# A change to a kernel

A Trainium2 kernel in raw Bass. Each change is traced through the code before it is run; then its result is given, and at the end why.

## The inputs

From the reference program:

~~~python
kernel_name = 'mk_macaron_d2_jaxref_r8_fcd4b0'
~~~

The reference program's inputs, by name, type and shape:

~~~text
L0_attn_x: float32 [16, 256, 128]
L0_attn_Wq: float32 [256, 128]
L0_attn_bq: float32 [256]
L0_attn_Wk: float32 [256, 128]
L0_attn_bk: float32 [256]
L0_attn_Wv: float32 [128, 128]
L0_attn_bv: float32 [128]
L0_attn_Wo: float32 [128, 128]
L0_attn_bo: float32 [128]
L0_attn_head_norm_w: float32 [16, 8]
L0_attn_lq1: float32 [16, 8]
L0_attn_lk1: float32 [16, 8]
L0_attn_lq2: float32 [16, 8]
L0_attn_lk2: float32 [16, 8]
L0_ffn_router_w: float32 [8, 128]
L0_ffn_experts_bias: float32 [8]
L0_ffn_w1: float32 [8, 128, 256]
L0_ffn_w3: float32 [8, 128, 256]
L0_ffn_w2: float32 [8, 256, 128]
L0_ffn_sw1: float32 [1, 128, 256]
L0_ffn_sw3: float32 [1, 128, 256]
L0_ffn_sw2: float32 [1, 256, 128]
L1_attn_q_w: float32 [128, 128]
L1_attn_k_w: float32 [128, 128]
L1_attn_v_w: float32 [128, 128]
L1_attn_o_w: float32 [128, 128]
L1_attn_cs_w1: float32 [32, 128]
L1_attn_cs_b1: float32 [32]
L1_attn_cs_w2: float32 [16, 32]
L1_attn_cs_b2: float32 [16]
L1_attn_decay_params: float32 [16, 8]
L1_ffn_ln_gamma: float32 [128]
L1_ffn_ln_beta: float32 [128]
L1_ffn_fc1_q: int32 [128, 512]
L1_ffn_fc1_scales: float32 [1, 512]
L1_ffn_fc1_bias: float32 [512]
L1_ffn_fc2_q: int32 [512, 128]
L1_ffn_fc2_scales: float32 [4, 128]
L1_ffn_fc2_bias: float32 [128]
~~~

## The kernel

This version passes the check below. Parts that the changes do not touch are left out, as marked.

~~~python
from contextlib import ExitStack
import numpy as np
import concourse.bass as bass
from concourse import mybir
F32 = mybir.dt.float32
F32R = mybir.dt.float32r
F16 = mybir.dt.float16
BF16 = mybir.dt.bfloat16
I32 = mybir.dt.int32
ALU = mybir.AluOpType
ACT = mybir.ActivationFunctionType
AX = mybir.AxisListType
P = 128
TG = 4
GN = TG * P
LN_EPS = 1e-5
REGION = 4096 + 256
PAD = 16
# ... lines 19 to 27 left out
        self.engine, self.sem, self.n = engine, sem, 0
# ... lines 29 to 33 left out
class Names:
# ... lines 35 to 41 left out
    def sem(self, name):
        sem = self.nc.alloc_semaphore(f"{self.prefix}_{name}")
        self.sems.append(sem)
        return sem
    def sb(self, name, shape, dt):
        return self.ctx.enter_context(self.nc.sbuf_tensor(f"{self.prefix}_{name}", shape, dt))
    def ps(self, name, shape, dt):
        return self.ctx.enter_context(self.nc.psum_tensor(f"{self.prefix}_{name}", shape, dt))
# ... lines 50 to 56 left out
        self.engine, self.sem, self.per_round = engine, sem, per_round
    def begin(self, g):
        self.g, self.k = g, 0
    def __call__(self, instruction, apart=None):
# ... lines 61 to 69 left out
class ExpertWeights:
    def __init__(self, nc, ctx, w, tiles):
# ... lines 72 to 75 left out
        nm = Names(nc, ctx, "exp")
# ... lines 77 to 84 left out
        self.earlier = nm.sb("earlier", [P, P], F16)
# ... lines 86 to 96 left out
        self.rows = nm.sb("rows", [P, 2, tiles], I32)
        self.gap = nm.sb("gap", [P, tiles], F32)
        self.router = nm.sb("router", [P, E], F32)
        self.before = nm.sb("before", [P, P], F32)
        self.consts_in = nm.sem("consts_in")
        rows = E * REGION + P * PAD + P
# ... lines 103 to 107 left out
    def load_consts(self, sp):
        w, E = self.w, self.region.shape[1]
        sp.dma_start(self.router[:], w["router_T"]).then_inc(self.consts_in, 16)
        sp.dma_start(self.rbias[:], w["router_bias"].broadcast_to([P, E])).then_inc(self.consts_in, 16)
        sp.dma_start(self.before[:], w["earlier"]).then_inc(self.consts_in, 16)
        sp.dma_start(self.region[:], w["region"].broadcast_to([P, E])).then_inc(self.consts_in, 16)
        sp.dma_start(self.slot_row[:], w["slot_row"].broadcast_to([P, SLOTS])).then_inc(self.consts_in, 16)
# ... lines 115 to 117 left out
def sorted_moe(nc, tag, x, ident, neghalf, made, ew, first_layer, fetched_here, x_in=None, later=None, deq=None, ahead=0):
# ... lines 119 to 143 left out
    at = {item: i for i, item in enumerate(items)}
# ... lines 145 to 163 left out
    with ExitStack() as ctx:
        nm = Names(nc, ctx, tag)
# ... lines 166 to 176 left out
        xT, run, rows, gap = ew.xT, ew.run, ew.rows, ew.gap
# ... lines 178 to 288 left out
        def _(sp):
# ... lines 290 to 321 left out
        def _(pool):
# ... lines 323 to 369 left out
        def _(a):
# ... lines 371 to 459 left out
        def _(dve):
# ... lines 461 to 502 left out
            def place_rows(b):
# ... lines 504 to 508 left out
                with nc.allow_low_precision(reason="whole numbers below 2**24"):
                    nc.vector.tensor_reduce(rows[:, :, tiles], placed[:, :, 0:n], op=ALU.add, axis=AX.X).then_inc(rows_ready, 1)
# ... lines 511 to 582 left out
            def dequantize():
                q1, q2, s1, s2, cols = later.q1, later.q2, later.s1, later.s2, later.cols
                dve.wait_ge(later.ffn_in, later.FFN_LOADS)
# ... lines 586 to 592 left out
                nc.vector.tensor_scalar(later.bias2[:], later.bias2[:], 0.25, None, ALU.mult)
# ... lines 594 to 597 left out
            def keep_gT(s):
                dve.wait_ge(gT_in_psum, s + 1)
                if s >= 2:
                    dve.wait_ge(u_ready, at["slot", s - 2] + 1)
# ... lines 602 to 662 left out
            if first_layer:
# ... lines 664 to 666 left out
                nc.vector.tensor_copy(pad_words[:, :, P + 1], ew.pad_of[:, E + 2:E + 3].broadcast_to([P, PAD])).then_inc(zeroed, 1)
                nc.vector.tensor_copy(ew.earlier[:], ew.before[:])
                nc.vector.tensor_copy(ew.ident_h[:], ident[:])
# ... lines 670 to 678 left out
            for g in range(0 if ahead else NG + 3):
# ... lines 680 to 700 left out
                if first_layer and g == 1:
                    split_down(slice(E, NE))
                if first_layer and g == NG:
                    split_down(slice(0, E))
# ... lines 705 to 731 left out
        def _(pe):
# ... lines 733 to 741 left out
            def router_product(g):
                pe.wait_ge(xT_ready, g - ahead + 1)
                if g > ahead:
                    pe.wait_ge(rows_ready, sum(end <= g for _, end in BATCHES))
                for t in range(TG):
                    cols = slice(t * P, (t + 1) * P)
# ... lines 748 to 752 left out
            def ranks(b):
# ... lines 754 to 758 left out
                nc.tensor.matmul(c_ps[:, b % 2, 0:n + 1].rearrange(flat), ew.earlier[:], either[:, b, 0:n + 1].rearrange(flat),
                                 start=True, stop=False, skip_group_check=True)
                for d in range(1, n + 1):
                    last = nc.tensor.matmul(c_ps[:, b % 2, d:n + 1].rearrange(flat), ew.ones[:], either[:, b, 0:n + 1 - d].rearrange(flat),
                                            start=False, stop=(d == n), skip_group_check=True)
                last.then_inc(ranks_in_psum, 1)
            def shared_up(g):
                for c in range(NC):
                    n = g * NC + c
                    for which, ps, done in ((0, g_ps, s_g), (1, u_ps, s_u)):
                        if n >= 2:
                            pe.wait_ge(s_act if which == 0 else s_h, n - 1)
                        cols = slice(c * P, (c + 1) * P)
# ... lines 772 to 774 left out
            def shared_down(g):
# ... lines 776 to 778 left out
                for t in range(TG):
                    n = 0
                    cols = slice(t * P, (t + 1) * P)
# ... lines 782 to 800 left out
            def expert_up(s):
                e = experts[s]
                i = at["slot", s]
# ... lines 804 to 815 left out
            def half_up(k):
                i = at["shared", k]
                g, rows_of = k * J // TG, slice(k * SLOT % GN, k * SLOT % GN + SLOT)
# ... lines 819 to 833 left out
            def half_down(k):
                i = at["shared", k]
                pe.wait_ge(lo_ready, i + 1)
                bank_read(i)
                for j in range(J):
                    n = 0
                    for c in range(NC):
                        cols = slice(c * SLOT + j * P, c * SLOT + (j + 1) * P)
# ... lines 842 to 846 left out
            def expert_down(s):
                e = experts.pop(s)
                i = at["slot", s]
                pe.wait_ge(lo_ready, i + 1)
                bank_read(i)
                for j in range(J):
                    n = 0
                    for c in range(NC):
                        cols = slice(c * SLOT + j * P, c * SLOT + (j + 1) * P)
# ... lines 856 to 895 left out
            def bias_product():
                pe.wait_ge(w1_ready, 1)
                for c in range(deq.NC):
                    last = nc.tensor.matmul(b_ps[:, c:c + 1], w1[:, c * P:(c + 1) * P], later.cols[:, 1:2], start=True, stop=True)
# ... lines 900 to 927 left out
class DiffWeights:
    def __init__(self, nc, ctx, w):
        self.w = w
        nm = Names(nc, ctx, "later")
        D, QKV = w["wqkv"].shape
        HD = w["rope_cos"].shape[2]
# ... lines 934 to 938 left out
        self.rope_cos = nm.sb("rope_cos", [P, 2, HD], F32)
        self.rope_sin = nm.sb("rope_sin", [P, 2, HD], F32)
        self.causal = nm.sb("causal", [P, P], F32)
        self.lam_in = nm.sb("lam_in", [P, *w["lam"].shape], F32)
        self.diff_in = nm.sem("diff_in")
    def load(self, sp):
        w = self.w
        sp.dma_start(self.wqkv[:], w["wqkv"]).then_inc(self.diff_in, 16)
        sp.dma_start(self.qkv_bias[:], w["qkv_bias"].broadcast_to(self.qkv_bias.shape)).then_inc(self.diff_in, 16)
        sp.dma_start(self.diff_wo[:], w["wo_T"]).then_inc(self.diff_in, 16)
        sp.dma_start(self.wo_bias[:], w["wo_bias"].broadcast_to([P, P])).then_inc(self.diff_in, 16)
# ... lines 950 to 952 left out
        sp.dma_start(self.causal[:], w["causal"]).then_inc(self.diff_in, 16)
        sp.dma_start(self.lam_in[:], w["lam"].unsqueeze(0).broadcast_to(self.lam_in.shape)).then_inc(self.diff_in, 16)
    DIFF_LOADS = 9 * 16
class LastWeights:
# ... lines 957 to 960 left out
        nm = Names(nc, ctx, "last")
# ... lines 962 to 975 left out
    def load(self, sp):
        w = self.w
        sp.dma_start(self.q1[:], w["fc1_q"]).then_inc(self.ffn_in, 16)
        sp.dma_start(self.s1[:], w["fc1_scales"].broadcast_to(self.s1.shape)).then_inc(self.ffn_in, 16)
        sp.dma_start(self.q2[:], w["fc2_q"].rearrange("(c p) d -> p c d", p=P)).then_inc(self.ffn_in, 16)
        sp.dma_start(self.s2[:], w["fc2_scales"].unsqueeze(0).broadcast_to(self.s2.shape)).then_inc(self.ffn_in, 16)
        sp.dma_start(self.cols[:], w["ffn1_cols"]).then_inc(self.ffn_in, 16)
        sp.dma_start(self.bias2[:], w["fc2_bias"].broadcast_to([P, P])).then_inc(self.ffn_in, 16)
# ... lines 984 to 987 left out
        sp.dma_start(self.lin_rows[:], w["rows"]).then_inc(self.lin_in, 16)
# ... lines 989 to 991 left out
class Dequantized:
    def __init__(self, nc, ctx, later):
        F = later.q1.shape[1]
        nm = Names(nc, ctx, "deq")
# ... lines 996 to 1000 left out
        self.bias2 = later.bias2
# ... lines 1002 to 1004 left out
def quantized_ffn(nc, tag, x, ident, neghalf, made, w, out_tiles=None, stored=None, ew=None):
# ... lines 1006 to 1008 left out
    with ExitStack() as ctx:
        nm = Names(nc, ctx, tag)
# ... lines 1011 to 1052 left out
        def _(sp):
# ... lines 1054 to 1060 left out
            for g in range(NG):
                sp.wait_ge(z_added, g + 1)
                tiles = slice(g * TG, (g + 1) * TG)
# ... lines 1064 to 1066 left out
        def _(pool):
# ... lines 1068 to 1073 left out
            def add_bias(g):
                pool.wait_ge(x_kept, g + 1)
                xs = x[:, g * TG:(g + 1) * TG]
                nc.gpsimd.tensor_tensor(xs, xs, w.bias2[:].unsqueeze(1).broadcast_to([P, TG, P]),
# ... lines 1078 to 1091 left out
        def _(a):
# ... lines 1093 to 1119 left out
        def _(dve):
# ... lines 1121 to 1205 left out
        def _(pe):
            def transpose_h(g):
# ... lines 1208 to 1210 left out
                for t in range(TG):
                    last = nc.tensor.transpose(t_ps[:, t * P:(t + 1) * P], hn[:, t], ident[:, :])
# ... lines 1213 to 1222 left out
            def down(g):
# ... lines 1224 to 1226 left out
                if ew:
                    nc.tensor.matmul(z_ps[:, g % 2].rearrange("p (t d) -> p t d", d=P), w.share[:],
                                     w.bias2_parts[:].unsqueeze(1).broadcast_to([P, TG, P]), start=True, stop=False, skip_group_check=True)
                for t in range(TG):
                    cols = slice(t * P, (t + 1) * P)
                    for c in range(NC):
                        last = nc.tensor.matmul(z_ps[:, g % 2, cols], y[:, g % 2, c, cols], w.w2[:, c],
                                                start=(c == 0 and not ew), stop=(c == NC - 1), skip_group_check=True)
# ... lines 1235 to 1244 left out
def diff_attention(nc, tag, x, ident, neghalf, made, later, ew, routed):
    HEADS, HD = 16, 8
    MAPS = 2 * HEADS
    CH = MAPS // 4
    S = 2 * P
    NB = (x.shape[1] - TG) // 2
    STEPS = 24
    HALF = 12
    LAG = 4
    RING = 6
    PAIRS = STEPS // 2
    QKV = 3 * MAPS * HD - MAPS * HD // 2
    QK = MAPS * HD
    PARTS = ((0, QK), (QK, QKV))
# ... lines 1259 to 1264 stand in the diff
        nm = Names(nc, ctx, tag)
        qkv_bias, wo_bias, head_w, lam_in = later.qkv_bias, later.wo_bias, later.head_w, later.lam_in
        rope_cos, rope_sin = later.rope_cos, later.rope_sin
# ... lines 1268 to 1276 stand in the diff
        stats = nm.sb("stats", [P, 2, 6], F32)
        mv = nm.sb("mv", [P, 2, 2], F32)
        var = nm.sb("var", [P, 2], F32)
        rstd = nm.sb("rstd", [P, 2], F32)
        xn = nm.sb("xn", [P, 2, P], F32)
        xT_hi = nm.sb("xT_hi", [P, S], F32R)
        xT_lo = nm.sb("xT_lo", [P, S], F32R)
        bias_rows = nm.sb("bias_rows", [2 * LO, QKV], F32R)
        wo_rows = nm.sb("wo_rows", [2 * LO, P], F32R)
        two_ones = nm.sb("two_ones", [2 * LO, P], F32R)
        v_new = nm.sb("v_new", [P, 2, HEADS, HD], F32)
        v = nm.sb("v", [P, 2, 2, HEADS, PACK], F32)
        by_cos = nm.sb("by_cos", [P, 2, 2 * MAPS, HD], F32)
        by_sin = nm.sb("by_sin", [P, 2, 2 * MAPS, HD], F32)
        rot = by_cos
        q_pack = nm.sb("q_pack", [P, 2, 2, MAPS, PACK], F16)
        k_pack = nm.sb("k_pack", [P, 2, MAPS, PACK], F16)
        qT = nm.sb("qT", [P, 2, CH, S], F16)
        qmT = nm.sb("qmT", [P, 2, CH, S], F16)
        kT = nm.sb("kT", [P, 2, CH, S], F16)
# ... lines 1297 to 1299 left out
        weighted = nm.sb("weighted", [P, 2, 2, HEADS // 2, 2, HD], F32)
        o = nm.sb("o", [P, 2, HEADS, HD], F32)
        osq = nm.sb("osq", [P, 2, HEADS, HD], F32)
        ms = nm.sb("ms", [P, 2, HEADS], F32)
        rms = nm.sb("rms", [P, 2, HEADS], F32)
        on = osq
        onT = nm.sb("onT", [P, S], F32)
        s_ps = nm.ps("s_ps", [P, 2, 512], F32)
# ... lines 1308 to 1336 left out
        packs_ready = nm.sem("packs_ready")
# ... lines 1338 to 1358 left out
        s_ready = nm.sem("s_ready")
# ... lines 1360 to 1362 left out
        st_ready = nm.sem("st_ready")
# ... lines 1364 to 1421 left out
        def _(sp):
            def turn(A, B, C, D, par):
# ... lines 1424 to 1435 left out
        def _(pool):
            def scale_of(b):
                pool.wait_ge(var_ready, b + 1)
                nc.gpsimd.tensor_tensor(rstd[:], var[:], neghalf[:, 0:2], ALU.pow).then_inc(rstd_ready, 1)
            def rms_of(b, half, j):
                if j == 0:
                    pool.wait_ge(ms_ready, b * 2 + half + 1)
                heads = slice(8 * half, 8 * half + 8)
                nc.gpsimd.tensor_tensor(rms[:, j, heads], ms[:, j, heads], neghalf[:, 0:8], ALU.pow).then_inc(rms_ready, 1)
            def keep_v(b, par):
                new = v_new[:].rearrange("p j h d -> p (j h) d")
                to = v[:, par].rearrange("p j h w -> p (j h) w")
                nc.gpsimd.tensor_copy(to[:, :, HD + 1:2 * HD + 1], new)
                nc.gpsimd.tensor_tensor(v[:, par, :, :, 0:HD], v_new[:],
                                        branch[:].unsqueeze(1).unsqueeze(3).broadcast_to([P, 2, HEADS, HD]), ALU.mult).then_inc(v_ready, 1)
            scale_of(0)
            pool.wait_ge(packs_ready, 3)
            nc.gpsimd.memset(v[:, :, :, :, HD:HD + 1].rearrange("p a b c d -> p (a b c) d"), 1.0).then_inc(packs_ready, 1)
            nc.gpsimd.memset(k_pack[:, :, :, 3 * HD:3 * HD + 1].rearrange("p a b c -> p (a b) c"), 1.0).then_inc(packs_ready, 1)
            def scatter(g, i):
                if i == 0:
                    pool.wait_ge(rows_ready, g + 1)
                    pool.wait_ge(n_lo, g + 1)
                t, k = divmod(i, 2)
                nc.gpsimd.indirect_dma_start(
                    out=ew.xs, out_offset=bass.IndirectOffsetOnAxis(ap=ew.rows[:, k, g * TG + t:g * TG + t + 1], axis=0),
                    in_=ew.xh[:, g % 2, t], in_offset=None).then_inc(scattered[g % 2], 16)
            def turn(A, B, C, D, par):
                norms, routes, places, sends = groups(D)
                for u in range(STEPS):
                    if C is not None:
                        key, m0, n = unit(u)
# ... lines 1468 to 1476 left out
                    if A is not None:
                        if u == 14:
                            wait_apart(pool, pack_hi, A * 4 + 4, made)
                            nc.gpsimd.memset(q_pack[:, par, :, :, 3 * HD], 0.0)
                            for j in range(2):
                                last = nc.gpsimd.tensor_tensor(q_pack[:, par, j, :, HD:2 * HD], rot[:, j, 0:MAPS],
                                                               q_pack[:, par, j, :, 0:HD], ALU.subtract)
# ... lines 1484 to 1492 left out
                    if B is not None and u == 4:
# ... lines 1494 to 1498 left out
                        keep_v(B, 1 - par)
# ... lines 1500 to 1505 left out
        def _(a):
            def zeros(n):
                return neghalf[:, 0:1].broadcast_to([P, n])
            nc.scalar.activation(v[:].rearrange("p a b c d -> p (a b c d)"), zeros(4 * HEADS * PACK), ACT.Copy, scale=0.0).then_inc(packs_ready, 1)
# ... lines 1510 to 1517 left out
            def turn(A, B, C, D, par):
                norms, routes, places, sends = groups(D)
                for u in range(STEPS):
# ... lines 1521 to 1524 left out
                    if C is not None:
                        a.wait_ge(st_ready, C * STEPS + u + 1)
# ... lines 1527 to 1529 left out
                        if u == 1:
                            a.wait_ge(qmT_in_psum, C * 2 + 2)
                            nc.scalar.activation(qmT[:, par, :, 0:P], m16[1].rearrange("p (c q) -> p c q", q=P),
# ... lines 1533 to 1554 left out
                    if A is not None:
# ... lines 1556 to 1567 left out
                        if u in (12, 13):
                            j = u - 12
                            a.wait_ge(rot_ready, A * 2 + j + 1)
                            if j == 0:
                                if below(A, 1):
                                    a.wait_ge(packs_ready, 5)
# ... lines 1574 to 1577 left out
                            src = rot[:, j, 0:MAPS].unsqueeze(2).broadcast_to([P, MAPS, 2, HD])
                            dst = q_pack[:, par, j].rearrange("p m (r d) -> p m r d", d=2 * HD)[:, :, :, 0:HD]
                            nc.scalar.activation(dst, src, ACT.Copy).then_inc(pack_hi, 1)
                            src = rot[:, j, MAPS:].unsqueeze(2).broadcast_to([P, MAPS, 2, HD])
                            dst = k_pack[:, j, :, 0:2 * HD].rearrange("p m (r d) -> p m r d", d=HD)
                            nc.scalar.activation(dst, src, ACT.Copy).then_inc(pack_hi, 1)
                        if u == 15:
                            a.wait_ge(packT_in_psum, A * 4 + 1)
                            nc.scalar.activation(kT[:, par, 0:4], m16[0].rearrange("p (c q) -> p c q", q=S),
                                                 ACT.Copy).then_inc(packT_ready, 1)
                        if u in (20, 21):
                            j = u - 20
                            a.wait_ge(packT_in_psum, A * 4 + 2 + j)
                            nc.scalar.activation(qT[:, par, :, j * P:(j + 1) * P], m16[1 - j].rearrange("p (c q) -> p c q", q=P),
                                                 ACT.Copy).then_inc(packT_ready, 1)
                    if B is not None and u == 22:
                        a.wait_ge(qmT_in_psum, B * 2 + 1)
                        nc.scalar.activation(qmT[:, 1 - par, :, P:], m16[1].rearrange("p (c q) -> p c q", q=P),
                                             ACT.Copy).then_inc(qmT_ready, 1)
                    if A is not None and u == 23:
                        a.wait_ge(packT_in_psum, A * 4 + 4)
                        nc.scalar.activation(kT[:, par, 4:8], m16[0].rearrange("p (c q) -> p c q", q=S),
# ... lines 1600 to 1602 left out
        def _(dve):
            once = Steps(dve, once_own, 0)
            once.begin(0)
# ... lines 1606 to 1614 left out
                a_step(last)
                a_step.end()
                nc.vector.tensor_scalar(var[:], mv[:, :, 1], LN_EPS, None, ALU.add).then_inc(var_ready, 1)
            statistics(0)
            dve.wait_ge(later.diff_in, later.DIFF_LOADS)
            once(nc.vector.tensor_copy(wqkv_hi[:], later.wqkv[:]))
            nc.vector.tensor_tensor(wqkv_lo[:], later.wqkv[:], wqkv_hi[:].bitcast(F32), ALU.subtract)
            def prepare_bias():
                once(nc.vector.memset(two_ones[:].bitcast(F32), 0.0))
                nc.vector.memset(two_ones[0:1].bitcast(F32), 1.0)
                nc.vector.memset(two_ones[LO:LO + 1].bitcast(F32), 1.0)
                once(nc.vector.tensor_copy(bias_rows[:], qkv_bias[0:2 * LO]))
# ... lines 1627 to 1640 stand in the diff
                if routed:
                    nc.vector.memset(going[:, :, 1:], 1.0)
                    nc.vector.memset(going[:, :, 0], 0.0)
                    nc.vector.memset(either[:], 0.0)
                    nc.vector.tensor_copy(ew.run[:], ew.region[:])
                dve.wait_ge(lam_exped, 1)
                once(nc.vector.tensor_tensor(branch[:], lam_exp[:, 1], lam_exp[:, 0], ALU.subtract))
                nc.vector.tensor_scalar(branch[:], branch[:], -LAMBDA_INIT, None, ALU.add).then_inc(prepared, 1)
            def add_fetched(A, i):
                if i == 0:
                    dve.wait_ge(fetched, A * 16)
                else:
# ... lines 1653 to 1657 left out
            def maxima(B, u, par):
                dve.wait_ge(s_ready, B * STEPS + u + 1)
                j, m0, n = score_unit(u)
                nc.vector.tensor_reduce(q_pack[:, par, j, m0:m0 + 4 * n - 3:4, 3 * HD], s_ps[:, u % 2].rearrange("p (m k) -> p m k", m=n),
                                        op=ALU.max, axis=AX.X, negate=True).then_inc(max_ready, 1)
            def weigh(b, half):
# ... lines 1664 to 1666 left out
                d_step(nc.vector.reciprocal(inv[:], m_ps[:].rearrange("p j (m w) -> p j m w", w=PACK)[:, :, :, HD]))
                cols = m_ps[:].rearrange("p j (h w) -> p (j h) w", w=2 * PACK)[:, :, HD + 1:2 * PACK - HD - 1]
                om = cols.rearrange("p a (r c) -> p a r c", r=2)[:, :, :, 0:HD]
                nc.vector.tensor_tensor(weighted[:, half].rearrange("p j h r d -> p (j h) r d"), om,
                                        inv[:].rearrange("p j (h r) -> p (j h) r", r=2).unsqueeze(3).broadcast_to([P, HEADS, 2, HD]),
                                        ALU.mult).then_inc(o_weighted, 1)
            def combine(b, half):
                dve.wait_ge(o_weighted, b * 2 + half + 1)
                heads = slice(8 * half, 8 * half + 8)
# ... lines 1676 to 1680 left out
                nc.vector.tensor_scalar(ms[:, :, heads], ms[:, :, heads], 1.0 / HD, RMS_EPS, ALU.mult, ALU.add).then_inc(ms_ready, 1)
            def rotate(A, j):
                hf = HD // 2
# ... lines 1684 to 1688 left out
                qk = m_ps[:, :, 0:QK].rearrange("p b (m d) -> p b m d", d=HD)
                cos = by_cos[:, j].rearrange("p (b m) d -> p b m d", b=2)
                sin = by_sin[:, j].rearrange("p (b m) d -> p b m d", b=2)
                nc.vector.tensor_tensor(cos, qk, rope_cos[:, j].unsqueeze(1).unsqueeze(1).broadcast_to([P, 2, MAPS, HD]), ALU.mult)
                for lo, hi in ((0, hf), (hf, 0)):
                    last = nc.vector.tensor_tensor(sin[:, :, :, lo:lo + hf], qk[:, :, :, hi:hi + hf],
                                                   rope_sin[:, j, lo:lo + hf].unsqueeze(1).unsqueeze(1).broadcast_to([P, 2, MAPS, hf]), ALU.mult)
# ... lines 1696 to 1721 left out
            def equals(k, values):
                own.settle()
                own.mark(nc.vector.tensor_tensor(equal[:], values[:], top[:, k].unsqueeze(2).broadcast_to([P, TG, E]), ALU.is_equal))
# ... lines 1725 to 1731 left out
            def take_logits(g):
                dve.wait_ge(logits_in_psum, g + 1)
                last = nc.vector.tensor_tensor(logits[:], r_ps, ew.rbias[:].unsqueeze(1).broadcast_to([P, TG, E]), ALU.add)
# ... lines 1735 to 1742 left out
            def mark_either(g):
# ... lines 1744 to 1746 left out
                own.mark(nc.vector.tensor_tensor(rest[:], chosen[:, 0], ew.region[:].unsqueeze(1).broadcast_to([P, TG, E]), ALU.mult))
            def take_ranks(g):
                dve.wait_ge(ranks_in_psum, g + 1)
                own.mark(nc.vector.tensor_tensor(base[:], c_ps[:, 0:TG], ew.run[:].unsqueeze(1).broadcast_to([P, TG, E]), ALU.add))
                own.settle()
                nc.vector.tensor_tensor(ew.run[:], ew.run[:], c_ps[:, TG], ALU.add).then_inc(ranks_taken, 1)
            def place_pairs(g):
                nc.vector.tensor_reduce(n_words[:, g % 2, :, 0], rest[:], op=ALU.add, axis=AX.X)
                dve.wait_ge(ranks_taken, g + 1)
                own.mark(nc.vector.tensor_tensor(placed[:], chosen[:], base[:].unsqueeze(1).broadcast_to([P, 2, TG, E]), ALU.mult))
            def number_rows(g):
                own.settle()
                with nc.allow_low_precision(reason="whole numbers below 2**24"):
                    nc.vector.tensor_reduce(ew.rows[:, :, g * TG:(g + 1) * TG], placed[:], op=ALU.add, axis=AX.X).then_inc(rows_ready, 1)
# ... lines 1761 to 1807 left out
            def turn(A, B, C, D, par):
                norms, routes, places, sends = groups(D)
                for u in range(STEPS):
                    if B is not None:
                        maxima(B, u, 1 - par)
# ... lines 1813 to 1827 left out
                    if D is not None:
                        if u == 11:
                            dve.wait_ge(rms_ready, D * 4 + 4)
                            nc.vector.tensor_tensor(on[:].rearrange("p j h d -> p (j h) d"), o[:].rearrange("p j h d -> p (j h) d"),
                                                    rms[:].rearrange("p j h -> p (j h)").unsqueeze(2).broadcast_to([P, 2 * HEADS, HD]),
# ... lines 1833 to 1838 left out
                    if A is not None:
# ... lines 1840 to 1859 left out
                        if u == 14:
                            dve.wait_ge(pack_hi, A * 4 + 4)
                            for j in range(2):
                                last = nc.vector.tensor_tensor(k_pack[:, j, :, 2 * HD:3 * HD], rot[:, j, MAPS:],
                                                               k_pack[:, j, :, 0:HD], ALU.subtract)
# ... lines 1865 to 1880 left out
            dve.wait_ge(x_added, NB)
        @block.tensor
        def _(pe):
            def products(B, C, u, par):
                if B is not None:
                    if below(B, 1) and u == 0:
                        pe.wait_ge(prepared, 3)
                    if not (below(B, 1) and u < 2):
                        pe.wait_ge(max_ready, B * STEPS + u - 1)
                    if u == 0:
                        pe.wait_ge(packT_ready, B * 4 + 3)
                    if u == 8:
# ... lines 1893 to 1904 stand in the diff
                    if u == 0:
                        pe.wait_ge(qmT_ready, C * 2 + 1)
                    if u == 4:
                        pe.wait_ge(qmT_ready, C * 2 + 2)
                    key, t0, tn = unit(u)
                    tw = 512 // tn
                def score(i):
# ... lines 1912 to 1933 stand in the diff
                if u == 0:
                    pe.wait_ge(v_ready, b + 1)
                    if not below(b, 1):
                        pe.wait_ge(oT_copied, b * 4)
                if u == HALF:
                    pe.wait_ge(oT_copied, b * 4 + 2)
                key = unit(u)[0]
                n = unit(u)[2]
                for part in ((1,) if key else (1, 0)):
                    for two in range(n // 2):
                        for w in (u, u + 1):
                            m0 = unit(w)[1]
                            pr = prob[:, w % RING].rearrange("p (m q) -> p m q", m=n)
                            for i in (2 * two, 2 * two + 1):
                                m = m0 + 4 * i
                                c, r = divmod(m % 16, 4)
                                rows = slice(64 * (r % 2) + 32 * (c % 2), 64 * (r % 2) + 32 * (c % 2) + 32)
                                col = r // 2 * S + part * P
                                src = pr[:, i, 0:P] if key else pr[:, i, part * P:(part + 1) * P]
                                last = nc.tensor.matmul(ot_ps[rows, c // 2, col:col + P], v[:, par, key, m // 8 * 4 + r], src,
                                                        start=bool(key) and r < 2, stop=not key, skip_group_check=True)
# ... lines 1955 to 1968 left out
            def router_product(g):
                pe.wait_ge(n_xT_ready, g + 1)
                for t in range(TG):
                    cols = slice(t * P, (t + 1) * P)
# ... lines 1973 to 1975 left out
            def ranks(g):
                pe.wait_ge(either_ready, g + 1)
                flat = "p t e -> p (t e)"
                nc.tensor.matmul(c_ps.rearrange(flat), ew.earlier[:], either[:].rearrange(flat), start=True, stop=False, skip_group_check=True)
                for d in range(1, TG + 1):
                    last = nc.tensor.matmul(c_ps[:, d:].rearrange(flat), ew.ones[:], either[:, 0:TG + 1 - d].rearrange(flat),
                                            start=False, stop=(d == TG), skip_group_check=True)
                last.then_inc(ranks_in_psum, 1)
            def turn(A, B, C, D, par):
                norms, routes, places, sends = groups(D)
                for u in range(STEPS):
                    if u == 0:
                        products(B, None, u, par)
                    if C is not None:
                        if u == 0:
                            pe.wait_ge(max_ready, (C + 1) * STEPS)
                            pe.wait_ge(qmT_ready, C * 2 + 1)
                            for c in range(CH):
                                last = nc.tensor.transpose(m16[1][:, c * P:(c + 1) * P],
                                                           q_pack[:, par, 0, 4 * c:4 * c + 4].rearrange("p m e -> p (m e)"), ident_h[:])
                            last.then_inc(qmT_in_psum, 1)
                    products(B if u else None, C, u, par)
                    if u % 2 == 0 and u >= LAG and C is not None:
                        values(C, (u - LAG) // 2, par)
                    if u % 2 == 0 and u < LAG and D is not None:
                        values(D, (STEPS - LAG + u) // 2, 1 - par)
                    if u == 1 and A is not None:
# ... lines 2003 to 2005 left out
                        for j in range(2):
                            last = nc.tensor.transpose(m_ps[:, 0, j * P:(j + 1) * P], xn[:, j], ident[:])
# ... lines 2008 to 2020 left out
                    if (u == 5 and D is not None) or (u == 17 and C is not None):
# ... lines 2022 to 2044 left out
                        for j in range(2):
                            for c in range(4):
                                last = nc.tensor.transpose(m_ps[:, j, c * P:(c + 1) * P],
                                                           oT[:, c // 2, (c % 2) * S + j * P:(c % 2) * S + (j + 1) * P], ident[:])
# ... lines 2049 to 2068 left out
                    if u == 13 and D is not None:
# ... lines 2070 to 2072 left out
                        for j in range(2):
                            last = nc.tensor.transpose(m_ps[:, 0, j * P:(j + 1) * P], on[:, j].rearrange("p h d -> p (h d)"), ident[:])
# ... lines 2075 to 2094 left out
                    if A is not None and u in (15, 22):
# ... lines 2096 to 2104 left out
                        for c in range(4):
                            for j in range(2):
                                last = nc.tensor.transpose(m16[0][:, c * S + j * P:c * S + (j + 1) * P],
                                                           k_pack[:, j, 4 * (h4 + c):4 * (h4 + c) + 4].rearrange("p m e -> p (m e)"), ident_h[:])
                        last.then_inc(packT_in_psum, 1)
                    if A is not None and u in (19, 20):
# ... lines 2111 to 2116 left out
                        for c in range(CH):
                            last = nc.tensor.transpose(m16[1 - j][:, c * P:(c + 1) * P],
                                                       q_pack[:, par, j, 4 * c:4 * c + 4].rearrange("p m e -> p (m e)"), ident_h[:])
                        last.then_inc(packT_in_psum, 1)
                    if B is not None and u == 21:
# ... lines 2122 to 2126 left out
                        for c in range(CH):
                            last = nc.tensor.transpose(m16[1][:, c * P:(c + 1) * P],
                                                       q_pack[:, 1 - par, 1, 4 * c:4 * c + 4].rearrange("p m e -> p (m e)"), ident_h[:])
                        last.then_inc(qmT_in_psum, 1)
            turns(pe, turn)
def linear_attention(nc, tag, x, ident, neghalf, made, later):
    NF = later.lin_wo.shape[1]
    CS = later.lin_c.shape[1]
    NG = x.shape[1] // TG - 1
    S = 2 * P
# ... lines 2137 to 2141 left out
    with ExitStack() as ctx:
        nm = Names(nc, ctx, tag)
        w_in, c_in, wo, cs2, b1, rows = later.lin_w, later.lin_c, later.lin_wo, later.lin_cs2, later.lin_b1, later.lin_rows
# ... lines 2145 to 2162 left out
        kT = nm.sb("kT", [P, 2, GN], F32)
# ... lines 2164 to 2210 left out
        def _(pool):
# ... lines 2212 to 2214 left out
            def outer(g, b, f):
# ... lines 2216 to 2218 left out
                nc.gpsimd.tensor_tensor(kv[:, f % RING], v_sb[:, (f // 2) % 2], kT[:, b], ALU.mult).then_inc(kv_pool, 1)
# ... lines 2220 to 2234 left out
        def _(a):
            a.wait_ge(later.lin_in, later.LIN_LOADS)
            nc.scalar.activation(tbase[:], rows[:, 1:2], ACT.Tanh, scale=0.5).then_inc(base_ready, 1)
# ... lines 2238 to 2260 left out
            def copy_kq(g, b, which):
                a.wait_ge(kq_in_psum, g * 2 + which + 1)
                nc.scalar.activation((kT, qT)[which][:, b], tkq_ps[:], ACT.Copy).then_inc(kq_ready, 1)
# ... lines 2264 to 2294 left out
        def _(dve):
            once = Steps(dve, once_own, 0)
            once.begin(0)
# ... lines 2298 to 2321 left out
            dve.wait_ge(later.lin_in, later.LIN_LOADS)
            once(nc.vector.tensor_copy(w_hi[:], w_in[:]))
            once(nc.vector.tensor_tensor(w_lo[:], w_in[:], w_hi[:].bitcast(F32), ALU.subtract))
            once(nc.vector.tensor_copy(c_hi[:], c_in[:]))
            once(nc.vector.tensor_tensor(c_lo[:], c_in[:], c_hi[:].bitcast(F32), ALU.subtract))
            dve.wait_ge(base_ready, 1)
            once(nc.vector.tensor_scalar(tbase[:], tbase[:], 0.5, 0.5, ALU.mult, ALU.add))
            once(nc.vector.tensor_scalar(lam_scale[:], tbase[:], 0.1, None, ALU.mult))
            once(nc.vector.tensor_scalar(lam_shift[:], tbase[:], 1.1, None, ALU.mult))
            nc.vector.tensor_scalar(half_b2[:], rows[:, 0:1], 0.5, None, ALU.mult).then_inc(prepared, 1)
# ... lines 2332 to 2334 left out
            def outer(g, b, f):
# ... lines 2336 to 2338 left out
                nc.vector.tensor_tensor(kv[:, f % RING], v_ps[:, 0], kT[:, b], ALU.mult).then_inc(kv_dve, 1)
# ... lines 2340 to 2378 left out
        def _(pe):
            def transpose_x(g):
# ... lines 2381 to 2383 left out
                for t in range(TG):
                    last = nc.tensor.transpose(tkq_ps[:, t * P:(t + 1) * P], xn[:, t], ident[:])
# ... lines 2386 to 2406 left out
            def output(g, b, f):
# ... lines 2408 to 2410 left out
                for t in range(TG):
                    last = nc.tensor.matmul(o_ps[:, b, t * P:(t + 1) * P], y[:, f % RING, t * P:(t + 1) * P], wo[:, f],
                                            start=(f == 0 and t == 0), stop=(f == NF - 1), skip_group_check=True)
# ... lines 2414 to 2439 left out
def build(nc, phases, x_d, const, ins, out_d):
    T = x_d.shape[0] * x_d.shape[1] // P
    NG = T // TG
    with ExitStack() as ctx:
        nm = Names(nc, ctx, "all")
        x = nm.sb("x", [P, T + TG, P], F32)
        ident = nm.sb("ident", [P, P], F32)
# ... lines 2447 to 2451 left out
        later = DiffWeights(nc, ctx, ins)
        experts = ExpertWeights(nc, ctx, ins, T)
        x_in = [nm.sem(f"x_in{q}") for q in range(4)]
        with nc.Block() as block:
            @block.sync
            def _(sp):
                sp.dma_start(ident[:], const["ident"]).then_inc(experts.consts_in, 16)
                for q in range(4):
                    tiles = slice(q * T // 4, (q + 1) * T // 4)
# ... lines 2461 to 2463 left out
                if "a" not in phases:
# ... lines 2465 to 2467 left out
                    later.load(sp)
            @block.vector
            def _(dve):
# ... lines 2471 to 2473 left out
        if "a" in phases:
            sorted_moe(nc, "moe0", x, ident, neghalf, made, experts, True, 1 if "b" in phases else T // TG, x_in, later)
        routed = NG - 1 if "a" in phases and "b" in phases and "c" in phases else 0
        if "b" in phases:
            diff_attention(nc, "diff", x, ident, neghalf, made, later, experts if "a" in phases else None, routed)
        last = LastWeights(nc, ctx, ins)
        dequantized = Dequantized(nc, ctx, last)
        if "c" in phases:
            sorted_moe(nc, "moe1", x, ident, neghalf, made, experts, "a" not in phases, ADDED if "d" in phases else T // TG, None, last,
                       dequantized, routed)
        else:
            with nc.Block() as block:
                @block.sync
                def _(sp):
                    last.load(sp)
        if "d" in phases:
            quantized_ffn(nc, "ffn0", x, ident, neghalf, made, dequantized, None, None, experts)
        if "e" in phases:
            linear_attention(nc, "lin", x, ident, neghalf, made, last)
        if "f" in phases:
            quantized_ffn(nc, "ffn1", x, ident, neghalf, made, dequantized, out_tiles, stored)
        else:
            with nc.Block() as block:
                @block.sync
                def _(sp):
# ... lines 2499 to 2501 left out
def layout(inputs):
# ... lines 2503 to 2505 left out
    d["ident"] = np.eye(P, dtype=np.float32)
# ... lines 2507 to 2518 left out
    HD = a["L0_attn_head_norm_w"].shape[1]
    def by_branch(w):
        return w.reshape(-1, 4, 2, HD, *w.shape[1:]).swapaxes(1, 2).reshape(w.shape)
# ... lines 2522 to 2533 left out
    d["causal"] = np.triu(np.full((P, P), -1e30, np.float32), 1)
# ... lines 2535 to 2541 left out
    d["rows"] = np.stack([np.repeat(a["L1_attn_cs_b2"], E1), a["L1_attn_decay_params"].reshape(-1)], axis=1)
# ... lines 2543 to 2550 left out
def program(nc, arrays, phases="abcdef"):
    ins = {k: nc.dram_tensor(f"in_{k}", v.shape, mybir.dt.from_np(v.dtype), kind="ExternalInput").ap()
# ... lines 2553 to 2563 left out
~~~

## The check

Each version is built for the chip and then run in the instruction-level simulator with its race detector on. The run must end, and the outputs must be finite and agree with the reference within bounds. A version can fail by a data race, a semaphore race, a deadlock, NaN or inf, wrong values, a read of memory that it has not written, or a refusal by the build. The simulator fills memory that was never written with NaN and refuses most reads of bytes that still belong to an earlier tile. The race detector takes semaphore waits and drains, with what follows from them, as order. Queue order serves between TensorE's matmuls and transposes, except in the row-tile case below; on another engine it does not order a compute instruction's write after an earlier compute instruction's read, whatever the distance. It also counts as data races, when nothing orders them, two engines on one PSUM bank and 32-partition quadrant, reads included; two matmuls from different row tiles of one tiling mode into one bank and quadrant; and two Pool instructions in which different Q7 cores both read or both write the same 16 partitions, the cores being counted from each operand's start partition. A wait on an engine's compute instruction covers its earlier compute instructions. Most reads of SBUF or PSUM bytes last written under another tensor's name are refused, padding included.

## Change 1, to the kernel above

~~~diff
--- before.py
+++ after.py
@@ -1259,6 +1259,7 @@
     LO = 32
     SCALE = HD ** -0.5
     PACK = 32
+    FAR = 60000.0
     RMS_EPS = 1e-6
     SEND_AT = {0: (10, 13, 16, 18, 19, 20, 22, 23), 4: (5, 16, 18, 20)}
     with ExitStack() as ctx:
@@ -1268,9 +1269,9 @@
         wqkv_hi = nm.sb("wqkv_hi", [P, QKV], F32R)
         wqkv_lo = nm.sb("wqkv_lo", [P, QKV], F32R)
         wo = nm.sb("wo", [P, P], F32)
-        ident_bf = nm.sb("ident_bf", [P, P], BF16)
+        own_block = nm.sb("own_block", [P, 4, P], BF16)
         ident_h = nm.sb("ident_h", [P, P], F16)
-        mask = nm.sb("mask", [P, 4, P], BF16)
+        triangle = nm.sb("triangle", [P, 4, 32], BF16)
         branch = nm.sb("branch", [P, HEADS], F32)
         lam_sum = nm.sb("lam_sum", [P, 2, HEADS], F32)
         lam_exp = nm.sb("lam_exp", [P, 2, HEADS], F32)
@@ -1627,14 +1628,29 @@
                 nc.vector.tensor_tensor(bias_rows[LO:2 * LO], qkv_bias[LO:2 * LO], bias_rows[LO:2 * LO].bitcast(F32),
                                         ALU.subtract).then_inc(prepared, 1)
             def prepare_packs():
-                nc.vector.memset(q_pack[:].bitcast(F32), 0.0).then_inc(packs_ready, 1)
-                nc.vector.memset(k_pack[:].bitcast(F32), 0.0).then_inc(packs_ready, 1)
+                once(nc.vector.memset(q_pack[:].bitcast(F32), 0.0))
+                once(nc.vector.memset(k_pack[:].bitcast(F32), 0.0))
+                for b in range(4):
+                    rows = slice(32 * b, 32 * b + 32)
+                    for j in range(2):
+                        at = 3 * HD + 1 + 3 * j
+                        if b:
+                            last_k = nc.vector.memset(k_pack[rows, j, :, at:at + b], FAR)
+                        if b < 3:
+                            last_q = nc.vector.memset(q_pack[rows, :, j, :, at + b:at + 3], -FAR)
+                        if b == 2 and j == 1:
+                            last_q.then_inc(packs_ready, 1)
+                last_k.then_inc(packs_ready, 1)
                 once(nc.vector.tensor_tensor(lam_in[:, 0:2], lam_in[:, 0:2], lam_in[:, 2:4], ALU.mult))
                 nc.vector.tensor_reduce(lam_sum[:], lam_in[:, 0:2], op=ALU.add, axis=AX.X).then_inc(lam_summed, 1)
                 nc.vector.tensor_copy(ident_h[:], ident[:]).then_inc(prepared, 1)
             def prepare_branch():
-                nc.vector.tensor_copy(ident_bf[:], ident[:])
-                nc.vector.tensor_copy(mask[:], later.causal[:].unsqueeze(1).broadcast_to([P, 4, P]))
+                once(nc.vector.memset(own_block[:], 0.0))
+                for r in range(4):
+                    rows = slice(32 * r, 32 * r + 32)
+                    for b in range(4):
+                        nc.vector.tensor_copy(own_block[rows, b, 32 * b:32 * b + 32], ident[rows, rows])
+                    nc.vector.tensor_copy(triangle[rows], later.causal[rows, rows].unsqueeze(1).broadcast_to([32, 4, 32]))
                 nc.vector.tensor_scalar(wo[:], later.diff_wo[:], head_w[:, 0:1], 1.0 - LAMBDA_INIT, ALU.mult, ALU.mult)
                 once(nc.vector.tensor_copy(wo_rows[:], wo_bias[0:2 * LO]))
                 nc.vector.tensor_tensor(wo_rows[LO:2 * LO], wo_bias[LO:2 * LO], wo_rows[LO:2 * LO].bitcast(F32), ALU.subtract)
@@ -1893,12 +1909,6 @@
                         pe.wait_ge(packT_ready, B * 4 + 4)
                     j, s0, sn = score_unit(u)
                     sw = 512 // sn
-                    if j:
-                        nc.tensor.matmul(s_ps[:, u % 2].rearrange("p (m k) -> p m k", k=P)[:, 1::2], ident_bf[:], mask[:, 0:2], start=True,
-                                         stop=False, skip_group_check=True)
-                    else:
-                        nc.tensor.matmul(s_ps[:, u % 2], ident_bf[:], mask[:].rearrange("p a b -> p (a b)"), start=True, stop=False,
-                                         skip_group_check=True)
                 if C is not None:
                     if not (below(C, 1) and u < 2):
                         pe.wait_ge(exp_ready, C * STEPS + u - 1)
@@ -1912,22 +1922,29 @@
                     c, r = divmod(s0 + 4 * i, 4)
                     rows = slice(32 * r, 32 * r + 32)
                     return nc.tensor.matmul(s_ps[:, u % 2, i * sw:(i + 1) * sw], qT[rows, 1 - par, c, j * P:(j + 1) * P],
-                                            kT[rows, 1 - par, c, 0:sw], start=False, stop=True, skip_group_check=True), rows
+                                            kT[rows, 1 - par, c, 0:sw], start=i == 0, stop=False, skip_group_check=True), rows
                 def score_T(i):
                     c, r = divmod(t0 + 4 * i, 4)
                     rows = slice(32 * r, 32 * r + 32)
                     q0 = P if key else 0
                     return nc.tensor.matmul(st_ps[:, u % 2, i * tw:(i + 1) * tw], kT[rows, par, c, key * P:(key + 1) * P],
                                             qmT[rows, par, c, q0:q0 + tw], start=True, stop=True)
+                def triangles(rows):
+                    out = s_ps[:, u % 2].rearrange("p (m k) -> p m k", m=sn)
+                    for b in range(4):
+                        k0 = sw - P + 32 * b
+                        last = nc.tensor.matmul(out[:, :, k0:k0 + 32], own_block[rows, b], triangle[rows, 0:sn], start=False, stop=(b == 3),
+                                                skip_group_check=True)
+                    return last
                 for quarter in range(4):
                     if B is not None and quarter * sn % 4 == 0:
-                        last, rows = score(quarter * sn // 4)
+                        _, rows = score(quarter * sn // 4)
                     if C is not None and quarter * tn % 4 == 0:
-                        last_T = score_T(quarter * tn // 4)
+                        last = score_T(quarter * tn // 4)
+                        if quarter * tn // 4 == tn - 1:
+                            last.then_inc(st_ready, 1)
                 if B is not None:
-                    last.then_inc(s_ready, 1)
-                if C is not None:
-                    last_T.then_inc(st_ready, 1)
+                    triangles(rows).then_inc(s_ready, 1)
             def values(b, pair, par):
                 u = 2 * pair
                 pe.wait_ge(prob_ready, b * STEPS + u + 2)
~~~

### Trace

1. The hunks in order.
- `FAR = 60000.0` is added.
- `ident_bf` becomes `own_block` [P, 4, P] BF16, and `mask` [P, 4, P] becomes `triangle` [P, 4, 32].
- `prepare_packs`: the two zero memsets go under `once`, ±FAR memsets fill pad columns of `k_pack` and `q_pack`, and the two `packs_ready` increments move to them.
- `prepare_branch`: `own_block` and `triangle` are filled quadrant by quadrant from `ident` and `later.causal`.
- `products`: the full-array mask matmul into `s_ps[:, u % 2]` is removed.
- `score` gets `start=i == 0`. `triangles` adds four matmuls into the same bank and carries `s_ready`. `st_ready` moves into the quarter loop.

2. Space and legality. `own_block` plus `triangle` take 1024 + 256 bytes, the same as the old 256 + 1024. 60000 is below the F16 maximum of 65504. The memsets and copies start at partitions 0, 32, 64 or 96 and have at most one input. `q_pack[rows, :, j, :, ...]` has three free dims. The triangle matmul has a stationary [32, 128] and a moving [32, sn, 32], both BF16 and both starting at partition 32r. Its output is [128, sn, 32] inside one bank.

3. Pad columns, with HD = 8. `at` = 25 for j = 0 and 28 for j = 1. The widest write ends at 31, inside PACK = 32, and column 24 is untouched.
- A key of block bk holds FAR in `at .. at+bk-1`. A query of block bq holds −FAR in `at+bq .. at+2`.
- They overlap only when bk > bq and the tile j is the same, since the two j ranges are disjoint.
- Each overlap adds −3.6e9, at most three times, which is finite in fp32. Later blocks of the same tile are masked.
- Do later writes destroy the constants? ScalarE writes `q_pack` columns 0:8 and 16:24 and `k_pack` 0:16. Pool writes 8:16 and 24. VectorE writes `k_pack` 16:24 and `q_pack` 24. Columns 25 to 30 survive.

4. Side effect on `score_T`. `qmT` comes from the same `q_pack`, so `st_ps` also carries −3.6e9 for future blocks. Those entries are the ones causality removes, and an exponential of them gives 0. The exp and probability masking lines are left out.

5. `packs_ready`. ScalarE adds 1, VectorE adds 2 and Pool adds 2, so the waits at 3 and 5 still match. `last_q` is incremented at b = 2, j = 1, the last `q_pack` write. `last_k` is the b = 3, j = 1 memset, the last `k_pack` write. Pool's two increments follow its `wait_ge(packs_ready, 3)`, so 3 can only be the ScalarE one plus both VectorE ones. Pool's memset of `k_pack` column 24 is therefore ordered after the zeroing. The FAR memsets follow the zeroing through `once`, used here in the pattern of `two_ones`. The body of `Steps` is left out.

6. `own_block` and `triangle` before their first read. `own_block` is zeroed whole under `once` and then copied into on disjoint ranges. `triangle` is written on all four quadrants. `prepare_branch` ends with `.then_inc(prepared, 1)`, and TensorE waits `prepared >= 3` at B's first step. A wait on that instruction covers the earlier VectorE ones. The call site of `prepare_branch` relative to the `diff_in` wait is left out; the old `mask` copy read `later.causal` from the same place.

7. Accumulation in `s_ps`. `score(0)` has `start=True` and writes 128 partitions. The Trainium skill, "PSUM — Partial Sum Buffer", states that such a matmul clears the written-bits of the whole bank on the quadrants it writes, and that a later matmul without the flag overwrites where the bit is clear.
- With sn = 4 and sw = 128, scores 1 to 3 overwrite their columns and set the bits.
- With sn = 2 and sw = 256, quarters 0 and 2 issue scores 0 and 1.
- The triangles then add onto set bits.
- `own_block[rows, b]` routes row k to partition 32b + k and adds zero elsewhere. `k0 = sw - P + 32b` gives 0, 32, 64, 96 for sw = 128, and 128 to 224 for sw = 256, which is the diagonal tile as in the old `[:, 1::2]`.
- The diagonal block of `causal` is the same strict upper triangle for every r, so the values agree with the old mask.

8. Row tiles within one step. `r = (s0 + 4i) % 4 = s0 % 4` for every i, and `triangles(rows)` uses that same `rows`. All writes to the bank in a step come from one row tile, so queue order serves. `s_ready` on the last triangle covers them all.

9. Row tiles across steps. Bank `u % 2` is reused at u + 2, possibly from another row tile. The removed block held no wait. `pe.wait_ge(max_ready, B * STEPS + u - 1)` remains.
- For B = 0, u = 2 it needs 1, the reduce of step 0, which waited `s_ready >= 1`.
- For B = 1, u = 0 it needs 23, step 22 of B = 0, the same bank.
- For u = 23 it needs step 21.
- The chain triangle, `s_ready`, reduce, `max_ready` orders both the earlier writes and the VectorE read before the new `start=True` matmul.
- Steps u and u + 1 use different banks, because `s_ps` is [P, 2, 512] F32.

10. `st_ready`. With tn = 4, the index equals 3 at quarter 3. With tn = 2, quarter 2 gives `2*2//4 = 1 = tn - 1`, while quarter 0 gives 0. That is one increment a step on the last `score_T`, as before. At u = 0 the calls `products(B, None, ...)` and `products(None, C, ...)` each give their single increment. `rows` is defined whenever B is set, and the reused name `last` is local.

11. Is cover lost through the move? `st_ready` now fires before the triangles, and at tn = 2 with sn = 4 it still precedes score 3 as it did before. ScalarE reads `st_ps`, a separate tensor from `s_ps`. The triangles read only constant buffers, which nothing rewrites. `s_ready` fires later than before and covers more. Its consumer `maxima` needs nothing that TensorE withholds before the triangles, so no cycle forms.

12. Weighing. Counts, initialisation, accumulation bits and mask values all close on printed lines. The riskiest new access is the row-tiled `start=True` score matmul reopening a bank last written from another row tile. It is closed by `pe.wait_ge(max_ready, B * STEPS + u - 1)`. The remaining risk lies in the left-out exp and masking lines meeting −3.6e9 and in the builder's handling of the strided triangle output. The version is expected to pass.

Verdict before the run: it passes the check (chance of passing: 77 in 100).

### Result

The version passed the check. It also gave the right result on a Trainium2 chip.

## Why change 1 passed

A near version failed with a data race:

~~~text
RaceCondition: Serialization hazard (Pool instruction with Q7 core 2 writing SBUF partitions 32-47 then Pool instruction with Q7 core 0 writing SBUF partitions 32-47): the earlier instruction is Pool instruction #160 and engine Pool is only synchronized with Pool instructions through #159 when the current instruction issues; two Q7 cores both reading, or both writing, the same 16 SBUF partitions at the same time can corrupt data and hang the Pool engine (seen on trn2 hardware). Make the Pool engine wait for the earlier instruction's completion before it issues the current one.
Earlier instruction:
[cut]
~~~

From that version to this one:

~~~diff
--- before.py
+++ after.py
@@ -1453,12 +1453,4 @@
             pool.wait_ge(packs_ready, 3)
             nc.gpsimd.memset(v[:, :, :, :, HD:HD + 1].rearrange("p a b c d -> p (a b c) d"), 1.0).then_inc(packs_ready, 1)
-            for b in range(4):
-                rows = slice(32 * b, 32 * b + 32)
-                for j in range(2):
-                    at = 3 * HD + 1 + 3 * j
-                    if b:
-                        nc.gpsimd.memset(k_pack[rows, j, :, at:at + b], FAR)
-                    if b < 3:
-                        nc.gpsimd.memset(q_pack[rows, :, j, :, at + b:at + 3], -FAR)
             nc.gpsimd.memset(k_pack[:, :, :, 3 * HD:3 * HD + 1].rearrange("p a b c -> p (a b) c"), 1.0).then_inc(packs_ready, 1)
             def scatter(g, i):
@@ -1637,6 +1629,17 @@
                                         ALU.subtract).then_inc(prepared, 1)
             def prepare_packs():
-                nc.vector.memset(q_pack[:].bitcast(F32), 0.0).then_inc(packs_ready, 1)
-                nc.vector.memset(k_pack[:].bitcast(F32), 0.0).then_inc(packs_ready, 1)
+                once(nc.vector.memset(q_pack[:].bitcast(F32), 0.0))
+                once(nc.vector.memset(k_pack[:].bitcast(F32), 0.0))
+                for b in range(4):
+                    rows = slice(32 * b, 32 * b + 32)
+                    for j in range(2):
+                        at = 3 * HD + 1 + 3 * j
+                        if b:
+                            last_k = nc.vector.memset(k_pack[rows, j, :, at:at + b], FAR)
+                        if b < 3:
+                            last_q = nc.vector.memset(q_pack[rows, :, j, :, at + b:at + 3], -FAR)
+                        if b == 2 and j == 1:
+                            last_q.then_inc(packs_ready, 1)
+                last_k.then_inc(packs_ready, 1)
                 once(nc.vector.tensor_tensor(lam_in[:, 0:2], lam_in[:, 0:2], lam_in[:, 2:4], ALU.mult))
                 nc.vector.tensor_reduce(lam_sum[:], lam_in[:, 0:2], op=ALU.add, axis=AX.X).then_inc(lam_summed, 1)
~~~

The FAR fills are the fragile spot. They write 32-partition slices, `rows = slice(32 * b, 32 * b + 32)`, over bytes just zeroed.

The near version issued them as `nc.gpsimd.memset`, right after the full-height `v` memset, with no wait between. The deciding rule comes from the check and the message: cores are counted from each operand's start partition, and two different Q7 cores may not write the same 16 partitions unordered. A full-height write puts core 2 on partitions 32-47. A slice starting at 32 puts core 0 there. The pair is likely the `v` memset (#160) and the b = 1 `k_pack` fill.

The Trainium skill, "GPSIMD Engine Reference", agrees that consecutive Pool instructions are no barrier between cores. On trn2 this has been seen to corrupt data and hang the engine, as the message says; no chip run of the near version is shown.

This version issues the fills as `nc.vector.memset`, so no Q7 core touches them. The zeroing goes under `once(...)`. The two `packs_ready` increments move to `last_q` and `last_k`, so `pool.wait_ge(packs_ready, 3)` follows every fill. The two Pool memsets that remain, on `v` and `k_pack`, span all 128 partitions from 0, so each partition keeps one core.

The trace in hindsight. Steps 5, 7 and 9 decided it: the `packs_ready` count of 1 + 2 + 2, the written-bits in `s_ps`, and the `max_ready` chain.

Step 5 counted the fills' increments as VectorE's, but the trace never weighed which engine should carry the sliced fills, the place where the near version broke. Step 2 checked their start partitions, inputs and free dims, not their engine.

Left-out lines carried several steps: step 4 (exp and masking), step 5 (the body of `Steps`), step 6 (the call site of `prepare_branch`), and steps 7 and 10 (sn and tn inferred without `score_unit` and `unit`). Step 12 therefore overstates when it says that all closes on printed lines.

The pass and the chip run settle both doubts of step 12 for these inputs: −3.6e9 through the exp, and the strided triangle output.

To carry over. When a change adds writes to partition slices that start above 0, check which engine issues them. On Pool, count cores from each operand's start partition against neighbouring unwaited Pool instructions; on VectorE, check the wait after the earlier write of the same bytes and that the ready increments sit on the last fill.
